# A change to a kernel

A Trainium2 kernel in raw Bass. Each change is traced through the code before it is run; then its result is given, and at the end why.

## The inputs

The reference program's inputs, by name, type and shape:

~~~text
x: float32 [16, 256, 256]
ctx_768: float32 [16, 77, 192]
mask_BxS2_bk0: bool [16, 77]
mask_BxS_bf1: bool [16, 256]
mask_BxS2_bf1: bool [16, 77]
L0_attn_W: float32 [256, 256]
L0_xattn_W_q: float32 [256, 512]
L0_xattn_W_k: float32 [192, 512]
L0_xattn_W_v: float32 [192, 512]
L0_xattn_W_o: float32 [512, 256]
L0_xattn_b_o: float32 [256]
L0_ffn_router_w: float32 [256, 8]
L0_ffn_router_b: float32 [8]
L0_ffn_W1: float32 [8, 256, 1024]
L0_ffn_b1: float32 [8, 1024]
L0_ffn_W2: float32 [8, 1024, 256]
L0_ffn_b2: float32 [8, 256]
L1_attn_ln1_g: float32 [256]
L1_attn_ln1_b: float32 [256]
L1_attn_ln2_g: float32 [256]
L1_attn_ln2_b: float32 [256]
L1_attn_time_mix_k: float32 [256]
L1_attn_time_mix_v: float32 [256]
L1_attn_time_mix_r: float32 [256]
L1_attn_time_decay: float32 [256]
L1_attn_time_first: float32 [256]
L1_attn_Wk: float32 [256, 256]
L1_attn_Wv: float32 [256, 256]
L1_attn_Wr: float32 [256, 256]
L1_attn_Wo: float32 [256, 256]
L1_attn_cmix_k: float32 [256]
L1_attn_cmix_r: float32 [256]
L1_attn_Wck: float32 [1024, 256]
L1_attn_Wcv: float32 [256, 1024]
L1_attn_Wcr: float32 [256, 256]
L1_xattn_Wq: float32 [256, 128]
L1_xattn_Wk: float32 [192, 128]
L1_xattn_Wv: float32 [192, 256]
L1_xattn_W_film_in: float32 [256, 512]
L1_xattn_b_film_in: float32 [512]
L1_xattn_W_film_out: float32 [256, 512]
L1_xattn_b_film_out: float32 [512]
L1_xattn_g_norm_in: float32 [256]
L1_xattn_b_norm_in: float32 [256]
L1_xattn_g_norm_out: float32 [256]
L1_xattn_b_norm_out: float32 [256]
L1_xattn_g_ffn: float32 [256]
L1_xattn_b_ffn: float32 [256]
L1_xattn_W1: float32 [256, 1024]
L1_xattn_b1: float32 [1024]
L1_xattn_W2: float32 [1024, 256]
L1_xattn_b2: float32 [256]
L1_xattn_log_dt: float32 [256]
L1_xattn_A_re: float32 [256, 64]
L1_xattn_A_im: float32 [256, 64]
L1_xattn_C_re: float32 [256, 64]
L1_xattn_C_im: float32 [256, 64]
L1_xattn_D_skip: float32 [256]
L1_xattn_mod_gate: float32 []
L1_ffn_weights: float32 [256, 256]
L1_ffn_scale: float32 [256]
L1_ffn_bias: float32 [256]
~~~

## The kernel

This version passes the check below. Parts that the changes do not touch are left out, as marked.

~~~python
from contextlib import ExitStack
import numpy as np
import concourse.bass as bass
from concourse import mybir
F32 = mybir.dt.float32
I32 = mybir.dt.int32
U32 = mybir.dt.uint32
U8 = mybir.dt.uint8
ALU = mybir.AluOpType
ACT = mybir.ActivationFunctionType
AX = mybir.AxisListType
P = 128
B, S, D = 16, 256, 256
KD = D // P
NT = B * S // P
# ... lines 16 to 22 left out
    engine.sem_inc(s["settled"], 1)
# ... lines 24 to 30 left out
def semaphores(nc, ctx, prefix, names):
    return groups(nc, ctx, (prefix, names))[0]
# ... lines 33 to 51 left out
        last = nc.vector.bn_stats(st[:, t, :], x)
# ... lines 53 to 56 left out
        last = nc.vector.bn_aggr(mv[:, t, :], st[:, t, :])
# ... lines 58 to 66 left out
def past(engine, sem, i):
    if i >= 0:
        engine.wait_ge(sem, i + 1)
def attention_and_router(nc, args, X, k, hot, xs_dram, chunks, cxT, cxU, sent, scattered):
    WINDOW, KEYS = 64, 192
    J, C, H, DH, E = 77, 192, 8, 64, 8
# ... lines 73 to 75 left out
    with ExitStack() as ctx:
        def sb(name, shape, dt=F32):
            return ctx.enter_context(nc.sbuf_tensor("A_" + name, shape, dt))
        def ps(name, shape):
            return ctx.enter_context(nc.psum_tensor("A_" + name, shape, F32))
# ... lines 81 to 84 left out
        rw, rb, number = sb("rw", [P, KD, E]), sb("rb", [P, E]), sb("number", [P, E])
# ... lines 86 to 119 left out
        def x_of(i):
            return X[:, 2 * i:2 * i + 2, :]
# ... lines 122 to 157 left out
        def _(pool):
# ... lines 159 to 173 left out
            def rstd(s, mv, var, out, i):
                pool.wait_ge(s["aggr"], i + 1)
                nc.gpsimd.tensor_scalar(var[:], mv[:, :, 1], EPS, None, ALU.add).then_inc(s["var"], 1)
                pool.wait_ge(s["var"], i + 1)
                nc.gpsimd.tensor_tensor(out[:], var[:], k["minus_half"][:], ALU.pow).then_inc(s["rstd"], 1)
# ... lines 179 to 212 left out
        def _(dve):
            ve = nc.vector
            def stats(s, st, mv, x, i):
                for t in range(2):
                    last = ve.bn_stats(st[:, t, :], x[:, t, :])
                last.then_inc(s["stats"], 1)
                dve.wait_ge(s["stats"], i + 1)
                for t in range(2):
                    last = ve.bn_aggr(mv[:, t, :], st[:, t, :])
                last.then_inc(s["aggr"], 1)
            def apply(s, mv, rs, x, h, i):
                dve.wait_ge(s["rstd"], i + 1)
                for t in range(2):
                    last = ve.tensor_scalar(h[:, t, :], x[:, t, :], mv[:, t, 0:1], rs[:, t:t + 1],
                                            ALU.subtract, ALU.mult)
                last.then_inc(s["h"], 1)
# ... lines 229 to 391 left out
        def _(act):
# ... lines 393 to 400 left out
            def queries(i, half):
                act.wait_ge(b[("q01", "q23")[half]], i + 1)
                ac.activation(qTB[:, 2 * half:2 * half + 2, :], p_qa[:, half, :].rearrange("p (m q) -> p m q", m=2),
                              ACT.Copy, scale=float(DH) ** -0.5).then_inc(b[("qT01", "qT23")[half]], 1)
            def queries_A(i):
                act.wait_ge(a["qp"], i + 1)
                ac.activation(qTA[:], p_qo[:], ACT.Copy).then_inc(a["qT"], 1)
# ... lines 408 to 416 left out
            def values(i):
                act.wait_ge(b["v"], i // 2 + 1)
                for parity, bank in ((0, p_out[0:J, :]), (1, p_turn[0:J].rearrange("p a b -> p (a b)"))):
                    ac.activation(v[:, parity, :], bank, ACT.Copy).then_inc(b["vcopy"], 1)
            def turned_probs_A(i):
                act.wait_ge(a["prTp"], i + 1)
                ac.activation(prTA[:], p_A[:], ACT.Copy).then_inc(a["prT"], 1)
# ... lines 424 to 441 left out
            def turned_probs_B(i, t):
                act.wait_ge(b[f"T{t}"], i + 1)
                src = p_qa if t == 0 else p_s
                ac.activation(prTB[:, :, t, :], src[0:J].rearrange("j a (c q) -> j (a c) q", q=P),
                              ACT.Copy).then_inc(b[f"prT{t}"], 1)
# ... lines 447 to 456 left out
            ac.activation(cxe[:, :, 1, :], cx[:, :, P:C], ACT.Copy).then_inc(ld["cxe"], 1)
# ... lines 458 to 492 left out
        def _(pe):
            te = nc.tensor
# ... lines 495 to 547 left out
            def scores_A(i):
                pe.wait_ge(a["qT"], i + 1)
# ... lines 550 to 589 left out
            def attend_A(i):
                pe.wait_ge(a["prT"], i + 1)
                pe.wait_ge(a["qT"], i + 1)
# ... lines 593 to 649 left out
            for n in range(B + 4):
# ... lines 651 to 656 left out
                if n == 3:
                    pe.wait_ge(ld["rw"], 32)
# ... lines 659 to 699 left out
def place_rows(nc, args, hot, place, owner, source, W2, loaded, sent, E, BLOCKS):
    with ExitStack() as ctx:
        def sb(name, shape, dt=F32):
            return ctx.enter_context(nc.sbuf_tensor("R_" + name, shape, dt))
        tot, row = sb("tot", [P, E]), sb("row", [P, NT, E])
# ... lines 705 to 709 left out
        c = semaphores(nc, ctx, "Rc", "number counts step place owner")
# ... lines 711 to 755 left out
def expert_blocks(nc, args, k, owner, source, xs_dram, ys_dram, W2, loaded, scattered, E, F, BLOCKS, X, y, ahead, lw, folded_film,
# ... lines 757 to 759 left out
    with ExitStack() as ctx:
        def sb(name, shape, dt=F32):
            return ctx.enter_context(nc.sbuf_tensor("F_" + name, shape, dt))
        def ps(name, shape):
            return ctx.enter_context(nc.psum_tensor("F_" + name, shape, F32))
        xs, b1, b2 = sb("xs", [P, XB, D]), sb("b1", [P, 2, FB]), sb("b2", [P, 2, D])
        st, mv = sb("st", [P, 6]), sb("mv", [P, 2])
        var, rstd = sb("var", [P, 1]), sb("rstd", [P, 1])
# ... lines 768 to 777 left out
        gate = sb("gate", [P, 1])
# ... lines 779 to 790 left out
        row = spare[0:1, 3840:4864]
# ... lines 792 to 810 left out
        def _(sp):
# ... lines 812 to 847 left out
            def store_film():
                sp.wait_ge(c["row"], 1)
                sp.dma_start(folded_row, row).then_inc(c["out"], 16)
                sp.wait_ge(c["fold"], 1)
                sp.dma_start(folded_film, Wvf).then_inc(c["out"], 16)
            def turn_kernel():
# ... lines 854 to 861 left out
                sp.dma_start(KT, kdram.rearrange("(k p) d -> p k d", p=P)).then_inc(c["again"], 16)
# ... lines 863 to 909 left out
        def _(pool):
            for i in range(BLOCKS):
# ... lines 912 to 914 left out
                nc.gpsimd.tensor_tensor(rstd[:], var[:], k["minus_half"][:, 0:1], ALU.pow).then_inc(s["rstd"], 1)
        @block.vector
        def _(dve):
            ve = nc.vector
            def stats(i):
                dve.wait_ge(dma[f"xs{i % XB}"], 16 * (i // XB + 1))
                ve.bn_stats(st[:], xs[:, i % XB, :]).then_inc(s["stats"], 1)
                dve.wait_ge(s["stats"], i + 1)
                ve.bn_aggr(mv[:], st[:]).then_inc(s["aggr"], 1)
            def normalise(i):
                dve.wait_ge(s["rstd"], i + 1)
# ... lines 926 to 950 left out
            def fold_row():
# ... lines 952 to 958 left out
                ve.tensor_tensor(row[:, 0:D], row[:, 0:D], g_in[0:1, :], ALU.mult).then_inc(c["row"], 1)
# ... lines 960 to 1045 left out
            def add_skip():
                dve.wait_ge(c["again"], 16)
# ... lines 1048 to 1106 left out
        def _(act):
# ... lines 1108 to 1127 left out
            def keep_film(kb):
                act.wait_ge(c["vf"], kb + 1)
                nc.scalar.activation(Wvf[:, kb, :].rearrange("p (a f) -> p a f", a=2), p_k2, ACT.Copy,
                                     scale=gate[:, 0:1]).then_inc(c["copied"], 1)
# ... lines 1132 to 1154 left out
                    last = nc.tensor.transpose(p_hT[:, kb * P:(kb + 1) * P], h[:, kb * P:(kb + 1) * P], k["ident"][:])
# ... lines 1156 to 1225 left out
def latest(engine, *users):
    for sem, i in users:
        if 0 <= i < B:
            engine.wait_ge(sem, i + 1)
            return
def mixing_and_state_space(nc, args, k, place, ys_dram, cxT, cxU, out, ahead, lw, folded_film, folded_row, spectrum_in):
    J, C, H, DH, DM = 77, 192, 4, 32, 4 * D
# ... lines 1233 to 1238 stand in the diff
    ROWS = ("L1_xattn_g_norm_out", "L1_xattn_b_norm_out", "L1_xattn_b2", "L1_ffn_bias")
    with ExitStack() as ctx:
        def sb(name, shape, dt=F32):
            return ctx.enter_context(nc.sbuf_tensor("E_" + name, shape, dt))
        def ps(name, shape):
            return ctx.enter_context(nc.psum_tensor("E_" + name, shape, F32))
        w = {"sign": sb("sign", [P, KD, D]), "scale": sb("scale", [P, D]), "Wvf": sb("Wvf", [P, 2, 4 * D]),
             "VW": sb("VW", [J + 1, 4 * D])}
        fourier = {"fwd": sb("fwd", [P, 2 * P]), "spec": sb("spec", [P, 4, D])}
        inv, Wq, Wk = sb("inv", [P, 2, P]), sb("Wq", [P, KD, P]), sb("Wk", [P, 2, P])
# ... lines 1249 to 1254 stand in the diff
        rowb = {n: sb(n, [P, D]) for n in ROWS}
        col = {n: ahead[n] for n in COLUMNS}
# ... lines 1257 to 1259 left out
        X = sb("X", [P, 2 * RING, D])
# ... lines 1261 to 1267 left out
        L1, L2, LE, L3, L4, L6 = (norm(n) for n in ("1", "2", "E", "3", "4", "6"))
        v2D, rsD, v2E, rsE = (sb(n, [P, 2]) for n in ("v2D", "rs2D", "v2E", "rs2E"))
        hD, n1D, x1 = sb("hD", [P, 2, 2, D]), sb("n1D", [P, 2, D]), sb("x1", [P, 2, D])
        mix, mixB = sb("mix", [P, 3, KD, S]), sb("mixB", [P, 2, 3, KD, S])
        cmix, cmixB = sb("cmix", [P, 2, KD, S]), sb("cmixB", [P, 2, 2, KD, S])
        diff, ex4 = sb("diff", [P, KD, S]), sb("ex4", [P, 4, KD, S])
        val, gate = sb("val", [P, KD, S]), sb("gate_", [P, KD, S])
# ... lines 1275 to 1283 left out
        am, amT = sb("am", [P, 2, J]), sb("amT", [J + 1, S])
        fo, tB = sb("fo", [P, 2, D]), sb("tB", [P, 4, D])
        tA, tC, tD = sb("tA", [P, 4, D]), u[:], x1[:]
        n3, xb = sb("n3", [P, 2, D]), sb("xb", [P, 2, D])
        ob = tB[:, 0:2]
        p_T, p_Y = ps("pT", [P, 2, 256]), ps("pY", [P, 2, 256])
        p_K, p_U, p_S = ps("pK", [P, 4, 256]), ps("pU", [P, 4, 256]), ps("pS", [P, 2, 512])
        row = {n: rowb[n][:].unsqueeze(1).to_broadcast([P, 2, D]) for n in ROWS}
        d = semaphores(nc, ctx, "D", "init cols ag1 rs1 rsD h n1 T1 mA mB mix kp vp rp diff val gate r4 r123 ppn ex "
                       "num den inv rw state op x1 ag2 rs2 n2 xx1")
# ... lines 1294 to 1300 stand in the diff
        block = ctx.enter_context(nc.Block())
# ... lines 1302 to 1307 stand in the diff
            return p_U[:].rearrange("p q d -> p (q d)").rearrange("p (a f) -> p a f", a=2) if b % 2 else p_S[:]
        @block.sync
        def _(sp):
# ... lines 1311 to 1334 left out
            def load_context(j):
                if j >= 2:
                    sp.wait_ge(e["fp1"], j - 1)
                sp.dma_start(VW[j % 2][0:J, :], vw_dram[j % 2, J * (j // 2):J * (j // 2) + J]).then_inc(cw[f"vw{j % 2}"], 16)
# ... lines 1339 to 1344 left out
            load_context(0)
            load_context(1)
# ... lines 1347 to 1358 stand in the diff
            steps = 0
            def chained(instruction):
                nonlocal steps
                steps += 1
                instruction.then_inc(step["pool"], 1)
# ... lines 1364 to 1370 stand in the diff
                        out=X[:, n % (2 * RING), :], out_offset=None, in_=ys_dram,
                        in_offset=bass.IndirectOffsetOnAxis(ap=place[:, n:n + 1].bitcast(U32), axis=0)
                    ).then_inc(fet[f"x{t % RING}"], 16)
            def rstd(aggr, L, sem, i, users):
                pool.wait_ge(aggr, i + 1)
                for user in users:
                    past(pool, user, i - 1)
                chained(g.tensor_scalar(L["var"][:], L["mv"][:, :, 1], EPS, None, ALU.add))
                chained(g.tensor_scalar(L["nm"][:], L["mv"][:, :, 0], -1.0, None, ALU.mult))
                settled()
                chained(g.tensor_tensor(L["rs"][:], L["var"][:], k["minus_half"][:], ALU.pow))
                settled()
                g.tensor_tensor(L["nmr"][:], L["nm"][:], L["rs"][:], ALU.mult).then_inc(sem, 1)
# ... lines 1384 to 1400 left out
            def state(t):
# ... lines 1402 to 1411 left out
                g.tensor_tensor(aa[:], aa[:], ex4[:, 3], ALU.add).then_inc(d["state"], 1)
            def add_norm_bias(i):
                pool.wait_ge(e["h"], i + 1)
                pool.wait_ge(e["agE"], i + 1)
                g.tensor_tensor(x_of(i), x_of(i), row["L1_xattn_b_norm_out"], ALU.add).then_inc(f["Xb"], 1)
            def add_b2(i):
                pool.wait_ge(e["xt"], i + 1)
                past(pool, f["x"], i - 1)
                g.tensor_tensor(xb[:], fo[:], row["L1_xattn_b2"], ALU.add).then_inc(e["xb"], 1)
            def add_x1(t):
                pool.wait_ge(d["x1"], t + 1)
                pool.wait_ge(d["h"], t + 1)
                g.tensor_tensor(x_of(t), x_of(t), x1[:], ALU.add).then_inc(d["xx1"], 1)
# ... lines 1425 to 1430 stand in the diff
            g.memset(pp[:], -1e38).then_inc(d["init"], 1)
# ... lines 1432 to 1436 left out
            g.memset(amT[64:J + 1, :], 1.0).then_inc(d["init"], 1)
# ... lines 1438 to 1442 left out
                pool.wait_ge(d["init"], 7 + hd)
# ... lines 1444 to 1470 stand in the diff
        def _(dve):
            v = nc.vector
            steps = 0
            def chained(instruction):
                nonlocal steps
                steps += 1
                instruction.then_inc(step["dve"], 1)
            def settled():
                dve.wait_ge(step["dve"], steps)
            def stats(L, x, sem):
                for a in range(2):
                    last = v.bn_stats(L["st"][:, a, :], x[:, a, :])
                chained(last)
                settled()
                for a in range(2):
                    last = v.bn_aggr(L["mv"][:, a, :], L["st"][:, a, :])
                last.then_inc(sem, 1)
# ... lines 1488 to 1507 left out
            def stats_1(t):
                dve.wait_ge(fet[f"x{t % RING}"], 32 * (t // RING + 1))
                past(dve, d["rsD"], t - 1)
                stats(L1, x_of(t), d["ag1"])
            def add_mix(t):
                dve.wait_ge(d["mA"], t + 1)
                past(dve, d["mB"], t - 1)
                v.tensor_tensor(mix[:], mix[:], mixB[:, (t + 1) % 2], ALU.add).then_inc(d["mix"], 1)
            def difference(t):
# ... lines 1517 to 1519 left out
                v.tensor_tensor(diff[:], pp[:], p_K[:, 0:2], ALU.subtract).then_inc(d["diff"], 1)
            def new_maximum(t):
                dve.wait_ge(d["r4"], t + 1)
                dve.wait_ge(d["diff"], t + 1)
                v.tensor_tensor(pp[:], p_K[:, 0:2], ex4[:, 3], ALU.add).then_inc(d["ppn"], 1)
            def numerator(t):
# ... lines 1526 to 1529 left out
                v.tensor_tensor(num[:], ex4[:, 0], aa[:], ALU.mult).then_inc(d["num"], 1)
# ... lines 1531 to 1534 left out
            def denominator(t):
                settled()
                v.tensor_tensor(ex4[:, 0], ex4[:, 0], ex4[:, 1], ALU.add).then_inc(d["den"], 1)
            def invert(t):
                dve.wait_ge(d["den"], t + 1)
                v.reciprocal(ex4[:, 0], ex4[:, 0]).then_inc(d["inv"], 1)
            def gated(t):
# ... lines 1542 to 1544 left out
                dve.wait_ge(d["gate"], t + 1)
                v.scalar_tensor_tensor(out=num[:], in0=gate[:], scalar=1.0, in1=num[:], op0=ALU.add,
                                       op1=ALU.mult).then_inc(d["rw"], 1)
            def residual(t):
# ... lines 1549 to 1551 left out
                v.scalar_tensor_tensor(out=x1[:], in0=p_Y[:], scalar=0.5, in1=hD[:, t % 2], op0=ALU.mult,
                                       op1=ALU.add).then_inc(d["x1"], 1)
                dve.wait_ge(d["x1"], t + 1)
# ... lines 1555 to 1571 left out
            def keys(j):
                past(dve, e["sc"], j - 1)
                chained(v.tensor_scalar(vbias[:], vmask[:, j, :], 1.0, 1e30, ALU.subtract, ALU.mult))
                dve.wait_ge(e["qT"], j + 1)
# ... lines 1576 to 1616 left out
            def film(j, t):
# ... lines 1618 to 1620 left out
                chained(v.tensor_tensor(u[:, t, :], u[:, t, :], p_S[:, 0, 0:D], ALU.mult))
                settled()
                v.tensor_tensor(u[:, t, :], u[:, t, :], p_S[:, 0, D:2 * D], ALU.add).then_inc(e["u"], 1)
                dve.wait_ge(e[f"fo{t}"], j + 1)
                v.tensor_tensor(hE[:, j % 2, t, :], hE[:, j % 2, t, :], p_S[:, 1, D:2 * D], ALU.add).then_inc(e["hs"], 1)
            def spectrum(i):
# ... lines 1627 to 1633 stand in the diff
                    v.tensor_tensor(dst, p_U[:], fourier["spec"][:, part:part + 1, :].to_broadcast([P, 4, D]), ALU.mult)
                for part, dst in ((2, tC), (3, tD)):
# ... lines 1636 to 1638 left out
                if i >= LAST:
                    dve.wait_ge(e["tAB"], i + 1)
                    chained(v.tensor_tensor(tB[:, 2:4], tB[:, 2:4], tD, ALU.add))
                    chained(v.tensor_tensor(tA[:, 2:4], tA[:, 2:4], tC, ALU.add))
                    settled()
# ... lines 1644 to 1654 left out
            def add_network(p):
                dve.wait_ge(e["ffp"], 2 * p + 2)
                dve.wait_ge(e["xb"], p + 1)
                v.tensor_tensor(xb[:], p_Y[:], xb[:], ALU.add).then_inc(f["xf"], 1)
                dve.wait_ge(f["xf"], p + 1)
                stats(L4, xb, f["ag4"])
            def norm_out(p):
                dve.wait_ge(f["rs4"], p + 1)
                dve.wait_ge(f["Xb"], p + 1)
                gO = rowb["L1_xattn_g_norm_out"]
                for a in range(2):
                    chained(v.scalar_tensor_tensor(out=xb[:, a, :], in0=xb[:, a, :], scalar=L4["mv"][:, a, 0:1], in1=gO[:],
                                                   op0=ALU.subtract, op1=ALU.mult))
                for a in range(2):
                    dve.wait_ge(step["dve"], steps - 1 + a)
# ... lines 1670 to 1677 stand in the diff
                    dve.wait_ge(f["out"], 16 * p)
                v.tensor_tensor(ob, p_U[:, 2:4], row["L1_ffn_bias"], ALU.add).then_inc(f["z"], 1)
            def bounded(p):
                dve.wait_ge(f["z"], p + 1)
                chained(v.tensor_scalar(ob, ob, 100.0, -100.0, ALU.min, ALU.max))
                settled()
                v.tensor_tensor(ob, ob, x_of(p), ALU.add).then_inc(f["ob"], 1)
            def sign_and_scale():
                sign = w["sign"][:]
# ... lines 1687 to 1691 left out
                v.tensor_tensor(sign, sign, w["scale"][:].unsqueeze(1).to_broadcast([P, KD, D]),
                                ALU.mult).then_inc(f["sign"], 1)
# ... lines 1694 to 1699 left out
            for n in range(B + 4):
                t, c, j, i, p = n, n - 1, n - 2, n - 3, n - 4
                if n == 1:
                    dve.wait_ge(d["init"], 10)
# ... lines 1704 to 1717 stand in the diff
                    scores(j)
                if 0 <= c < B:
# ... lines 1720 to 1734 stand in the diff
                    gated(t)
                if 0 <= c < B:
# ... lines 1737 to 1744 left out
                    average(j)
                if t + 2 < B:
# ... lines 1747 to 1754 stand in the diff
                    keys(c)
        @block.scalar
        def _(act):
            a_ = nc.scalar
            steps = 0
            def chained(instruction):
                nonlocal steps
                steps += 1
                instruction.then_inc(step["act"], 1)
            def settled():
                act.wait_ge(step["act"], steps)
            def apply(L, x, y, sem):
                for a in range(2):
                    last = a_.activation(y[:, a, :], x[:, a, :], ACT.Identity, bias=L["nmr"][:, a:a + 1],
                                         scale=L["rs"][:, a:a + 1])
                last.then_inc(sem, 1)
            def again(h, y, r, sem):
# ... lines 1772 to 1802 left out
            def values(t):
# ... lines 1804 to 1806 left out
                a_.activation(val[:], p_K[:, 2:4], ACT.Copy).then_inc(d["val"], 1)
            def gates(t):
                act.wait_ge(d["rp"], t + 1)
                a_.activation(gate[:], p_Y[:], ACT.Tanh, scale=0.5).then_inc(d["gate"], 1)
# ... lines 1811 to 1823 left out
            def exps_D(t):
# ... lines 1825 to 1827 left out
                a_.activation(ex4[:], ex4[:], ACT.Exp, scale=-1.0).then_inc(d["ex"], 1)
# ... lines 1829 to 1832 left out
            def gate_channel(t):
                act.wait_ge(z["rr"], t + 1)
                past(act, z["x"], t - 1)
                a_.activation(gate2[:], p_Y[:], ACT.Tanh, scale=0.5).then_inc(z["gate2"], 1)
# ... lines 1837 to 1840 left out
            def square(t, half):
# ... lines 1842 to 1844 left out
                a_.activation(part, part, ACT.Square).then_inc(z[f"kk{half}"], 1)
# ... lines 1846 to 1855 left out
            def turned(sem, to, i):
                act.wait_ge(sem, i + 1)
                a_.activation(xT[:], p_T[:], ACT.Copy).then_inc(to, 1)
            def queries(j):
                act.wait_ge(e["qk"], j + 1)
                past(act, e["kTz"], j - 1)
                a_.activation(qkT[:], p_T[:].rearrange("p a q -> p (a q)")[:, 0:S + J], ACT.Copy).then_inc(e["qT"], 1)
# ... lines 1863 to 1869 left out
            def keep_context(*batches):
                for b in batches:
# ... lines 1872 to 1875 left out
                    a_.activation(held[0:count, b % 2, :].rearrange("j (a f) -> j a f", a=2), context_bank(b)[0:count],
                                  ACT.Copy).then_inc(e["vc"], 1)
            def average(j):
# ... lines 1879 to 1881 left out
                a_.activation(amT[0:J, :], p_T[0:J, 0, :], ACT.Copy).then_inc(e["amT"], 1)
            def film(j, t):
                past(act, e["xb"], j - 1)
                act.wait_ge(e[f"fp{t}"], j + 1)
                a_.activation(fo[:, t, :], p_S[:, 1, 0:D], ACT.Copy).then_inc(e[f"fo{t}"], 1)
# ... lines 1887 to 1895 left out
            def gelu(i, half):
                for bank in range(2):
                    act.wait_ge(e[f"gp{half}{bank}"], i + 1)
                    for q in (2 * bank, 2 * bank + 1):
                        fb = 4 * half + q
                        last = a_.activation(hid[:, fb, :], p_U[:, q, :], ACT.Gelu, bias=b1[:, fb:fb + 1])
                    last.then_inc(e[f"g{half}{bank}"], 1)
            def h_6(p):
                act.wait_ge(f["rs6"], p + 1)
# ... lines 1905 to 1910 stand in the diff
            n_1(0)
            act.wait_ge(d["cols"], 2)
# ... lines 1913 to 1916 left out
            for n in range(B + 4):
# ... lines 1918 to 1924 left out
                    gates(t)
                    falls(t)
# ... lines 1927 to 1938 stand in the diff
                if t + 1 < B:
# ... lines 1940 to 1956 left out
                if 0 <= i < B:
                    turned_3(i)
# ... lines 1959 to 1967 stand in the diff
                    average(j)
                if t < B:
# ... lines 1970 to 1985 left out
        def _(pe):
            te = nc.tensor
            def turn(x):
                for a in range(2):
                    for kb in range(KD):
                        last = te.transpose(p_T[:, kb, a * P:(a + 1) * P], x[:, a, kb * P:(kb + 1) * P], k["ident"][:])
                return last
            def rows_times(x, W, to):
                for a in range(2):
                    for kb in range(KD):
                        last = te.matmul(to[:, a, :], x[:, kb, a * P:(a + 1) * P], W[:, kb, :],
                                         start=kb == 0, stop=kb == KD - 1)
# ... lines 1998 to 2004 stand in the diff
                    for kb in range(KD):
                        last = te.matmul(to[:, o, :], Wkvr[:, m, kb, o * P:(o + 1) * P], mix[:, m, kb, :],
                                         start=kb == 0, stop=kb == KD - 1)
                return last
            def keys_D(n, t):
                pe.wait_ge(d["mix"], t + 1)
                latest(pe, (z["rl10"], n - 2), (d["ppn"], n - 1))
                mixed(0, p_K[:, 0:2]).then_inc(d["kp"], 1)
            def values_D(n, t):
                latest(pe, (z["rl11"], n - 2), (d["val"], n - 1))
                mixed(1, p_K[:, 2:4]).then_inc(d["vp"], 1)
# ... lines 2016 to 2018 left out
            def out_product(n, t):
                pe.wait_ge(d["rw"], t + 1)
                latest(pe, (z["g2"], n - 1), (d["gate"], n))
                rows_times(num, Wo, p_Y).then_inc(d["op"], 1)
# ... lines 2023 to 2026 left out
            def receptance(n, c):
                pe.wait_ge(z["cmix"], c + 1)
                latest(pe, (d["gate"], n), (f["xf"], n - 4), (d["x1"], n - 1))
                rows_times(cmix[:, 1], Wcr, p_Y).then_inc(z["rr"], 1)
            def channel(n, c, half):
                for bank in range(2):
                    if half:
                        pe.wait_ge(z[f"rl0{bank}"], c + 1)
# ... lines 2035 to 2041 left out
                    last.then_inc(z[f"kkp{half}{bank}"], 1)
# ... lines 2043 to 2056 left out
            def queries_keys(j):
# ... lines 2058 to 2062 left out
                te.matmul(p_T[:, 1, 0:J], Wk[rows, 1, :], cxU[rows, j % 2, j // 2, :], start=False, stop=True).then_inc(e["qk"], 1)
            def scores(j):
                pe.wait_ge(e["qT"], j + 1)
# ... lines 2066 to 2092 left out
            def film(j, t):
                if t == 0:
                    pe.wait_ge(e["amT"], j + 1)
# ... lines 2096 to 2110 left out
            def inverse(n, i):
                pe.wait_ge(e["Y"], 2 * i + 2)
                latest(pe, (z["gate2"], n - 1), (d["gate"], n), (f["xf"], n - 4))
                for a in range(2):
                    for part in range(2):
                        last = te.matmul(p_Y[:, a, :], inv[:, part, :], tA[:, 2 * a + part, :],
                                         start=part == 0, stop=part == 1)
# ... lines 2118 to 2124 stand in the diff
                    pe.wait_ge(e["n3T"], i + 1)
                    pe.wait_ge(e["tAB"], i + 1)
# ... lines 2127 to 2133 stand in the diff
                        for kb in range(KD):
                            last = te.matmul(p_U[:, q, :], W1[:, kb, fb * P:(fb + 1) * P], xT[:, kb, :],
                                             start=kb == 0, stop=kb == KD - 1)
                    last.then_inc(e[f"gp{half}{bank}"], 1)
            def network(n, i, a, first, end):
                if a == 0:
                    latest(pe, (d["x1"], n), (z["g2"], n - 1), (e["Yr"], n - 3))
                for fb in range(first, end):
                    if a == 0 and fb % 2 == 0:
                        pe.wait_ge(e[f"g{fb // 4}{fb // 2 % 2}"], i + 1)
                    last = te.matmul(p_Y[:, a, :], hid[:, fb, a * P:(a + 1) * P], W2[:, fb, :],
# ... lines 2145 to 2147 left out
            def turn_6(n, p):
                pe.wait_ge(f["h6"], p + 1)
                latest(pe, (z["cB"], n - 1), (e["qT"], n - 2), (e["amT"], n - 3), (e["n3T"], n - 4))
                turn(n3).then_inc(f["T6"], 1)
            def project(n, p):
# ... lines 2153 to 2158 stand in the diff
            pe.wait_ge(lw["kvr"], 48)
            for n in range(B + 4):
# ... lines 2161 to 2164 left out
                if n == 4:
                    pe.wait_ge(f["sign"], 1)
# ... lines 2167 to 2175 left out
                    receptance_D(n, t)
                if n == 0:
# ... lines 2178 to 2195 stand in the diff
                if n == 1:
                    context(8)
# ... lines 2198 to 2209 left out
                    out_product(n, t)
                if n == 0:
# ... lines 2212 to 2225 stand in the diff
                    film(j, 0)
# ... lines 2227 to 2230 left out
def build(nc, args, out):
    E, F = 8, 1024
    BLOCKS = (B * S + E * (P - 1)) // P
    FB = F // P
    with ExitStack() as ctx:
        def sb(name, shape, dt=F32):
            return ctx.enter_context(nc.sbuf_tensor(name, shape, dt))
        k = {"ident": sb("ident", [P, P]), "zero": sb("zero", [P, P]), "minus_half": sb("minus_half", [P, 2])}
# ... lines 2239 to 2244 left out
        lw = semaphores(nc, ctx, "Lw", "kvr columns masks rows first second third")
# ... lines 2246 to 2250 left out
        with ExitStack() as early:
# ... lines 2252 to 2255 left out
            sent = {"ones": early.enter_context(nc.sbuf_tensor("C_ones", [P, P], F32)),
                    "seen": seen,
                    "rank": early.enter_context(nc.sbuf_tensor("C_rank", [P, NT], F32))}
            loaded = list(semaphores(nc, early, "C", " ".join(f"w{e}" for e in range(E))).values())
            scattered = semaphores(nc, early, "Cx", "scattered")["scattered"]
# ... lines 2261 to 2298 left out
~~~

## The check

Each version is built for the chip and then run in the instruction-level simulator with its race detector on. The run must end, and the outputs must be finite and agree with the reference within bounds. A version can fail by a data race, a semaphore race, a deadlock, NaN or inf, wrong values, a read of memory that it has not written, or a refusal by the build. The simulator fills memory that was never written with NaN and refuses most reads of bytes that still belong to an earlier tile.

## Change 1, to the kernel above

~~~diff
--- before.py
+++ after.py
@@ -1233,6 +1233,7 @@
     FB = DM // P
     RING = 8
     LAST = B - 3
+    HELD = 4
     ROWS_OF_PARITY = B // 2 * J
     TILES = 2 * -(-ROWS_OF_PARITY // P)
     TAKEN = float(np.float32(-3e38))
@@ -1249,6 +1250,7 @@
         W1, W2 = sb("W1", [P, KD, DM]), sb("W2", [P, FB, D])
         held = W2[:].rearrange("p f d -> p (f d)").rearrange("p (s f) -> p s f", s=2)
         VW = (w["VW"][:], w["Wvf"][0:J + 1, 0, :])
+        held_x = nc.dram_tensor("held_x", (RING - HELD, S, D), F32).ap()
         vw_dram = nc.dram_tensor("context_film", (2, ROWS_OF_PARITY, 4 * D), F32).ap()
         Wkvr, Wo = ahead["Wkvr"], sb("Wo", [P, KD, D])
         Wck, Wcv, Wcr = sb("Wck", [P, KD, DM]), sb("Wcv", [P, FB, D]), sb("Wcr", [P, KD, D])
@@ -1294,7 +1296,8 @@
         z = semaphores(nc, ctx, "Dc", "T2 cA cB cmix rr gate2 kkp00 kkp01 kkp10 kkp11 rl00 rl01 rl10 rl11 kk0 kk1 vv0 vv g2 x")
         e = semaphores(nc, ctx, "E", "agE rsE rsE2 h n1 Th hT qk qT kTz scp sc nmx ex am amp amT vcp vc fp0 fp1 u hs "
                        "fo0 fo1 Up tAB Y yp Yr xt ag3 rs3 n3 T3 n3T gp00 gp01 gp10 gp11 g00 g01 g10 g11 ffp xb")
-        f = semaphores(nc, ctx, "Ef", "sign xf ag4 rs4 Xb x ag6 rs6 h6 T6 h6T zp z ob out")
+        f = semaphores(nc, ctx, "Ef", "sign xf ag4 rs4 Xb x ag6 rs6 h6 T6 h6T zp z ob out "
+                       "spilled4 spilled5 spilled6 spilled7 again out0 out1 out2 out3")
         step = semaphores(nc, ctx, "Es", "dve pool act masks")
         cw = semaphores(nc, ctx, "Ec", "kept0 kept1 vw0 vw1 wide")
         fet = semaphores(nc, ctx, "Ex", " ".join(f"x{n}" for n in range(RING)))
@@ -1302,6 +1305,14 @@
         def x_of(t):
             a = 2 * (t % RING)
             return X[:, a:a + 2, :]
+        def last_x(q):
+            return x_of(q) if q >= RING else mixB[:, (q - HELD) // 3, (q - HELD) % 3]
+        def last_h(q):
+            return hD[:, q % 2]
+        def last_hT(q):
+            return (val, gate)[q % 2]
+        def last_out(q):
+            return ex4[:, q % 4]
         def context_rows(b):
             return slice(P * (b // 2), min(P * (b // 2) + P, ROWS_OF_PARITY))
         def context_bank(b):
@@ -1347,12 +1358,26 @@
             sp.dma_start(W2[:], args["L1_xattn_W2"].rearrange("(k p) o -> p k o", p=P)).then_inc(cw["wide"], 16)
             load_context(2)
             load_context(3)
-            for p in range(B):
-                sp.wait_ge(f["ob"], p + 1)
-                sp.dma_start(out[p].rearrange("(s p) d -> p s d", p=P), ob).then_inc(f["out"], 16)
-                if p + 4 < B:
-                    load_context(p + 4)
-            sp.wait_ge(f["out"], 16 * B)
+            for p in range(B - 4):
+                if p < HELD:
+                    sp.wait_ge(f["ob"], p + 1)
+                    sp.dma_start(out[p].rearrange("(s p) d -> p s d", p=P), ob).then_inc(f["out"], 16)
+                elif p < RING:
+                    sp.wait_ge(f["x"], p + 1)
+                    sp.dma_start(held_x[p - HELD].rearrange("(s p) d -> p s d", p=P), x_of(p)).then_inc(f[f"spilled{p}"], 16)
+                load_context(p + 4)
+            for q in range(HELD, RING):
+                sp.wait_ge(f[f"spilled{q}"], 16)
+            sp.wait_ge(d["mix"], B)
+            sp.wait_ge(d["mB"], B)
+            for q in range(HELD, RING):
+                sp.dma_start(last_x(q), held_x[q - HELD].rearrange("(s p) d -> p s d", p=P)).then_inc(f["again"], 16)
+            for q in range(HELD, B):
+                sp.wait_ge(f["ob"], q + 1)
+                sp.dma_start(out[q].rearrange("(s p) d -> p s d", p=P), last_out(q)).then_inc(f[f"out{q % 4}"], 16)
+            sp.wait_ge(f["out"], 16 * HELD)
+            for m in range(4):
+                sp.wait_ge(f[f"out{m}"], 16 * ((B - HELD) // 4))
         @block.gpsimd
         def _(pool):
             g = nc.gpsimd
@@ -1364,7 +1389,10 @@
             def settled():
                 pool.wait_ge(step["pool"], steps)
             def gather(t):
-                past(pool, f["ob"], t - RING)
+                if t - RING < HELD:
+                    past(pool, f["ob"], t - RING)
+                else:
+                    pool.wait_ge(f[f"spilled{t - RING}"], 16)
                 for a in range(2):
                     n = 2 * t + a
                     g.indirect_dma_start(
@@ -1425,6 +1453,8 @@
             def first(t):
                 rstd(d["ag1"], L1, d["rs1"], t, (d["h"],))
                 twice(L1, v2D, rsD, d["rsD"], t, (d["n1"],))
+            def last_rstd(q):
+                rstd(f["ag6"], L6, f["rs6"], q, (f["h6"],))
             gather(0)
             for x in (aa[:], bb[:], mixB[:, 1]):
                 g.memset(x, 0.0).then_inc(d["init"], 1)
@@ -1444,27 +1474,46 @@
             first(1)
             for n in range(B + 4):
                 t, c, i, p = n, n - 1, n - 3, n - 4
+                if n == B + 3:
+                    last_rstd(B - 2)
                 if 0 <= p < B:
                     rstd(f["ag4"], L4, f["rs4"], p, (f["x"],))
                 if n + 3 < B:
                     gather(n + 3)
-                if 0 <= p < B:
-                    rstd(f["ag6"], L6, f["rs6"], p, (f["h6"],))
+                if 0 <= p < HELD:
+                    last_rstd(p)
+                if n == B + 1:
+                    last_rstd(6)
+                if n == B + 2:
+                    last_rstd(8)
+                if n == B + 3:
+                    last_rstd(B - 1)
                 if 0 <= i < LAST:
                     spectrum(i)
                 if 0 <= i < B:
                     rstd(e["ag3"], L3, e["rs3"], i, (e["n3"],))
+                if n == B + 2:
+                    last_rstd(9)
                 if t < B:
                     state(t)
                 if 0 <= i < B:
                     add_norm_bias(i)
                     add_b2(i)
+                if n == B:
+                    last_rstd(4)
+                if n == B + 1:
+                    last_rstd(7)
+                if n == B + 2:
+                    for q in range(10, 14):
+                        last_rstd(q)
                 if 0 <= c < B:
                     rstd(e["agE"], LE, e["rsE"], c, (e["h"],))
                     twice(LE, v2E, rsE, e["rsE2"], c, (e["n1"],))
                 if t < B:
                     rstd(d["ag2"], L2, d["rs2"], t, (d["n2"],))
                     add_x1(t)
+                if n == B:
+                    last_rstd(5)
                 if t + 2 < B:
                     first(t + 2)
         @block.vector
@@ -1627,7 +1676,7 @@
                 dve.wait_ge(e["Up"], i + 1)
                 past(dve, e["yp"], i - 1)
                 if i >= 2:
-                    dve.wait_ge(f["out"], 16 * (i - 1))
+                    dve.wait_ge(f["out"], 16 * min(i - 1, HELD))
                 past(dve, d["xx1"], min(i + 2, B - 1))
                 past(dve, d["n2"], min(i + 2, B - 1))
                 for part, dst in ((0, tA[:]), (1, tB[:])):
@@ -1670,8 +1719,29 @@
                     last = v.scalar_tensor_tensor(out=x_of(p)[:, a, :], in0=xb[:, a, :], scalar=L4["rs"][:, a:a + 1],
                                                   in1=x_of(p)[:, a, :], op0=ALU.mult, op1=ALU.add)
                 last.then_inc(f["x"], 1)
-                dve.wait_ge(f["x"], p + 1)
-                stats(L6, x_of(p), f["ag6"])
+            def last_stats(q):
+                dve.wait_ge(f["x"], q + 1)
+                past(dve, f["rs6"], q - 1)
+                if HELD <= q < RING:
+                    dve.wait_ge(f["again"], 16 * (RING - HELD))
+                stats(L6, x_of(q) if q < HELD else last_x(q), f["ag6"])
+            def last_output(q):
+                dve.wait_ge(f["zp"], q + 1)
+                if q < HELD + 4:
+                    dve.wait_ge(d["state"], B)
+                    dve.wait_ge(d["rw"], B)
+                else:
+                    dve.wait_ge(f[f"out{q % 4}"], 16 * ((q - HELD) // 4))
+                y = last_out(q)
+                v.tensor_tensor(y, p_K[:, 2:4], row["L1_ffn_bias"], ALU.add).then_inc(f["z"], 1)
+                dve.wait_ge(f["z"], q + 1)
+                chained(v.tensor_scalar(y, y, 100.0, -100.0, ALU.min, ALU.max))
+                settled()
+                v.tensor_tensor(y, y, last_x(q), ALU.add).then_inc(f["ob"], 1)
+            def last_step(q):
+                if q - 3 >= HELD:
+                    last_output(q - 3)
+                last_stats(q)
             def output(p):
                 dve.wait_ge(f["zp"], p + 1)
                 if p:
@@ -1704,14 +1774,25 @@
                 if n == 3:
                     sign_and_scale()
                     dve.wait_ge(lw["third"], 64)
+                if n == B + 3:
+                    last_output(11)
+                    last_stats(14)
                 if 0 <= p < B:
                     add_network(p)
+                if n == B + 3:
+                    last_output(12)
                 if 0 <= i < B:
                     film(i, 1)
                 if t < B:
                     difference(t)
                 if 0 <= p < B:
                     norm_out(p)
+                if 0 <= p < HELD:
+                    last_stats(p)
+                if n == B + 3:
+                    last_stats(15)
+                    for q in (13, 14, 15):
+                        last_output(q)
                 if t < B:
                     new_maximum(t)
                 if 0 <= j < B:
@@ -1720,15 +1801,24 @@
                     add_channel_mix(c)
                 if 0 <= i < B:
                     spectrum(i)
+                if n == B + 1:
+                    last_step(6)
+                if n == B + 2:
+                    last_step(8)
                 if 0 <= j < B:
                     take(j, 0)
                     take(j, 1)
                 if 0 <= i < B:
                     scale_out(i)
+                if n == B + 2:
+                    for q in range(9, 14):
+                        last_step(q)
                 if t < B:
                     numerator(t)
-                if 0 <= p < B:
+                if 0 <= p < HELD:
                     output(p)
+                if n == B:
+                    last_step(4)
                 if t < B:
                     denominator(t)
                     invert(t)
@@ -1747,8 +1837,12 @@
                     stats_1(t + 2)
                 if t + 1 < B:
                     add_mix(t + 1)
-                if 0 <= p < B:
+                if 0 <= p < HELD:
                     bounded(p)
+                if n == B:
+                    last_step(5)
+                if n == B + 1:
+                    last_step(7)
                 if 0 <= j < B:
                     film(j, 0)
                 if 0 <= c < B:
@@ -1905,6 +1999,26 @@
                 past(act, e["T3"], p)
                 past(act, f["T6"], p - 1)
                 apply(L6, x_of(p), n3, f["h6"])
+            def last_turned(q):
+                act.wait_ge(f["T6"], q + 1)
+                if q < HELD + 2:
+                    act.wait_ge(d["state"], B)
+                    act.wait_ge(d["rw"], B)
+                else:
+                    act.wait_ge(f["zp"], q - 1)
+                a_.activation(last_hT(q)[:], p_K[:, 0:2], ACT.Copy).then_inc(f["h6T"], 1)
+            def last_norm(q):
+                act.wait_ge(f["rs6"], q + 1)
+                if q < HELD + 2:
+                    act.wait_ge(d["x1"], B)
+                else:
+                    act.wait_ge(f["T6"], q - 1)
+                apply(L6, last_x(q), last_h(q), f["h6"])
+            def last_step(q):
+                if q - 2 >= HELD:
+                    last_turned(q - 2)
+                if q - 1 >= HELD:
+                    last_norm(q - 1)
             act.wait_ge(lw["columns"], 16 * (len(COLUMNS) + 3))
             a_.activation(decay[:], col["time_decay"][:], ACT.Exp).then_inc(d["cols"], 1)
             h_1(0)
@@ -1927,12 +2041,25 @@
                 if 0 <= c < B:
                     channel_mixes_B(c)
                     gate_channel(c)
-                if 0 <= p < B:
+                if 0 <= p < HELD:
                     h_6(p)
+                if n == B + 1:
+                    last_step(6)
+                if n == B + 2:
+                    last_step(8)
+                    last_step(9)
+                if n == B + 3:
+                    last_turned(12)
+                    last_norm(13)
+                    last_turned(13)
+                    last_norm(14)
+                    last_turned(14)
+                    last_norm(15)
+                    last_turned(15)
                 if 0 <= c < B:
                     rectify(c, 0, 0)
                     rectify(c, 0, 1)
-                if 0 <= p < B:
+                if 0 <= p < HELD:
                     turned(f["T6"], f["h6T"], p)
                 if t < B:
                     exps_D(t)
@@ -1959,9 +2086,18 @@
                 if 0 <= j < B:
                     exps_E(j)
                     n_E(j)
+                if n == B + 2:
+                    last_step(10)
                 if 0 <= i < B:
                     gelu(i, 0)
                     gelu(i, 1)
+                if n == B:
+                    last_step(5)
+                if n == B + 1:
+                    last_step(7)
+                if n == B + 2:
+                    for q in (11, 12, 13):
+                        last_step(q)
                 if 0 <= c < B:
                     h_E(c)
                 if 0 <= j < B:
@@ -1998,7 +2134,7 @@
                 return last
             def turn_1(n, t):
                 pe.wait_ge(d["n1"], t + 1)
-                latest(pe, (f["h6T"], n - 4), (z["cB"], n - 1), (d["mB"], n))
+                latest(pe, (f["h6T"], n - 4 if n - 4 < HELD else -1), (z["cB"], n - 1), (d["mB"], n))
                 turn(n1D).then_inc(d["T1"], 1)
             def mixed(m, to):
                 for o in range(KD):
@@ -2118,7 +2254,7 @@
                 last.then_inc(e["yp"], 1)
             def turn_3(n, i):
                 pe.wait_ge(e["n3"], i + 1)
-                latest(pe, (d["mB"], n + 1), (f["h6T"], n - 4), (z["cB"], n - 1))
+                latest(pe, (d["mB"], n + 1), (z["cB"], n - 1), (e["qT"], n - 2), (e["amT"], n - 3))
                 turn(n3).then_inc(e["T3"], 1)
             def hidden(i, half):
                 if not half:
@@ -2127,7 +2263,7 @@
                 for bank in range(2):
                     if half:
                         pe.wait_ge(e[f"g0{bank}"], i + 1)
-                    elif bank:
+                    elif bank and i - 1 < HELD:
                         past(pe, f["z"], i - 1)
                     for q in (2 * bank, 2 * bank + 1):
                         fb = 4 * half + q
@@ -2153,6 +2289,28 @@
                 pe.wait_ge(f["h6T"], p + 1)
                 latest(pe, (e["tAB"], n - 3), (e["g11"], n - 4))
                 rows_times(xT, w["sign"], p_U[:, 2:4]).then_inc(f["zp"], 1)
+            def last_turn(q):
+                pe.wait_ge(f["h6"], q + 1)
+                if q == HELD:
+                    pe.wait_ge(z["rl10"], B)
+                else:
+                    pe.wait_ge(f["h6T"], q)
+                for a in range(2):
+                    for kb in range(KD):
+                        last = te.transpose(p_K[:, kb, a * P:(a + 1) * P], last_h(q)[:, a, kb * P:(kb + 1) * P], k["ident"][:])
+                last.then_inc(f["T6"], 1)
+            def last_project(q):
+                pe.wait_ge(f["h6T"], q + 1)
+                if q == HELD:
+                    pe.wait_ge(z["rl11"], B)
+                else:
+                    pe.wait_ge(f["z"], q)
+                rows_times(last_hT(q), w["sign"], p_K[:, 2:4]).then_inc(f["zp"], 1)
+            def last_step(q):
+                if q - 2 >= HELD:
+                    last_project(q - 2)
+                if q - 1 >= HELD:
+                    last_turn(q - 1)
             pe.wait_ge(lw["second"], 16)
             context(0, 1)
             turn_1(-1, 0)
@@ -2178,18 +2336,24 @@
                     context(2, 3)
                 if 0 <= i < B:
                     forward(i)
+                if n == B + 1:
+                    last_step(6)
+                if n == B + 2:
+                    last_step(8)
                 if 0 <= c < B:
                     receptance(n, c)
                     channel(n, c, 0)
-                if 0 <= p < B:
+                if 0 <= p < HELD:
                     turn_6(n, p)
                 if 0 <= c < B:
                     channel(n, c, 1)
                 if 0 <= i < B:
                     inverse(n, i)
+                if n == B + 2:
+                    last_step(9)
                 if t + 1 < B:
                     turn_1(n, t + 1)
-                if 0 <= p < B:
+                if 0 <= p < HELD:
                     project(n, p)
                 if n == 0:
                     context(4, 5)
@@ -2212,14 +2376,34 @@
                     context(6, 7)
                 if n == 1:
                     context(9)
+                if n == B + 2:
+                    last_step(10)
                 if 0 <= i < B:
                     hidden(i, 1)
+                    if n == B + 2:
+                        last_step(11)
                     network(n, i, 0, 0, FB)
+                    if n == B + 2:
+                        last_step(12)
                     network(n, i, 1, 0, FB // 2)
                 if 0 <= j < B:
                     turn_average(n, j)
                 if 0 <= i < B:
                     network(n, i, 1, FB // 2, FB)
+                if n == B:
+                    last_step(5)
+                if n == B + 1:
+                    last_step(7)
+                if n == B + 2:
+                    last_step(13)
+                if n == B + 3:
+                    last_project(12)
+                    last_turn(13)
+                    last_project(13)
+                    last_turn(14)
+                    last_project(14)
+                    last_turn(15)
+                    last_project(15)
                 if 0 <= c < B:
                     turn_E(n, c)
                 if 0 <= j < B:
~~~

### Trace

1. The hunks in order:
- `HELD = 4`, and DRAM `held_x` of shape (4, 256, 256).
- Nine new names in the `Ef` semaphore group.
- Aliases: `last_x` (q 4..7 in `mixB`, from 8 in `X`), `last_h` in `hD`, `last_hT` in `val`/`gate`, `last_out` in `ex4`.
- SP: outputs 0..3 as before, spills of tiles 4..7, reload into `mixB`, then twelve outputs.
- Pool: `gather` waits on spills, and `last_rstd` is placed by n.
- DVE: `spectrum` waits `min(i - 1, HELD)`; `last_stats` and `last_output` are new.
- ACT: `last_norm`, `last_turned`.
- PE: new lists in `turn_1` and `turn_3`, a narrower z wait in `hidden`, and `last_turn`/`last_project` in p_K.

2. Resources. SBUF does not grow. The groups D, Dc, E, Ef, Es, Ec, Ex and Lw give 32+20+46+24+4+5+8+8 = 147 semaphores, against the 256 on the core, of which some are reserved. Nine more is a small addition. Shapes: `mixB[:, a, b]`, `hD[:, a]`, `val`, `gate` and `ex4[:, a]` are all [128, 2, 256]. DMA touches only SBUF and DRAM; Pool gets no PSUM operand.

3. Can a gather overwrite a tile still needed? `gather(8)` waits ob>=1 and `gather(11)` ob>=4. `gather(12)`, at Pool n=9, waits spilled4>=16. SP issues that spill after x>=5, which DVE reaches at n=8 in `norm_out(4)`. After f["x"], the only reader of slot 4 is the spill. `gather(15)` at n=12 waits spilled7, with x>=8 from n=11. Each spill has its own semaphore, and 16 means landed data.

4. Does SP stall before it spills? Its p=3 trip needs fp1>=6 for `load_context(7)`, film 5 at n=7. At p=4 it spills, then `load_context(8)` needs fp1>=7, film 6 at n=8. The p=11 trip loads context 15 after fp1>=14, before n=16. No spill or context load is stranded.

5. Reload. q=4,5,6,7 map to `mixB` (0,0), (0,1), (0,2), (1,0). The last reader is `add_mix(15)`, covered by `d["mix"] >= 16`; the last ACT write is covered by `d["mB"] >= 16`. `keys_D(15)` and `turn_3` at n=14 already need those same counts, so they are reached. All four spills are awaited before `held_x` is read. The four reloads share `again`, but every consumer waits for 64, the total, so partial completions cannot satisfy it.

6. p_T after the old turns leave. For n>=8 `turn_1` skips h6T and takes cB(n-1), the reader that `turn_6` used to wait for. `turn_3` at n=15 and 16 takes cB(14) and cB(15); at n=17 qT(15); at n=18 amT(15). This matches the retirement order in the `turn_6` list. The exact place of `turn_3` is in left-out lines.

7. Removed `hidden` wait. With i=4, z(3) is still awaited. From i=5, `project(i - 1)` no longer writes `p_U[:, 2:4]`, and e["tAB"] covers the spectrum reads. `ob` inside tB is last written by output 3; `spectrum` waits out>=64 from i=5.

8. p_K. `last_turn(4)` writes bank 0 after rl10>=16, and `last_project(4)` writes bank 1 after rl11>=16. Next, `last_turn(5)` waits h6T>=5, so ACT has read bank 0. `last_project(5)` waits z>=5, so DVE has read bank 1. The two halves are separate 2 KiB banks, so no collision or cleared group follows. The printed p_K users are over by then.

9. Reused SBUF. `last_norm(4)` and (5) wait x1>=16, the residual reads of `hD`. `last_norm(6)` waits T6>=5, so turn 4 is done. `last_turned(4)` and (5) wait state and rw at 16; `last_turned(6)` waits zp>=5, so project 4 has read `val`. Output 4 waits the same two totals. Output 8 reuses `ex4[:, 0]` after out0>=16, output 12 after out0>=32. SP ends at 48 on each, three DMAs apiece.

10. L6 statistics. `last_stats(q)` waits rs6>=q before rewriting mv. `rstd` waits h6>=q before rewriting rs and nmr. Each single buffer is closed by its own consumer.

11. Deadlock at n=16? DVE stats 4, Pool rstd 4, ACT norm 4, PE turn 4 form a line. DVE stats 5 needs rs6>=5, already posted. Pool does rsE(15) before rstd 5, so `h_E(15)` can follow. Nothing loops.

12. n=17. PE step 6 projects 4 (h6T>=5) and turns 5 (h6>=6). DVE step 7 outputs 4 after zp>=5, posting z=5. PE step 7 then projects 5 and turns 6, whose h6>=7 needs Pool rstd 6 and DVE stats 6; both precede it. DVE film(15,0) follows, and PE has passed step 7 by then.

13. n=18 is tightest. PE step 8 needs z>=6 from DVE step 8, which follows spectrum(15), whose Up comes from forward(15), ahead of PE step 8. PE step 9 needs z>=7 from DVE step 9, after scale_out(15); inverse(15) precedes PE step 9. PE step 10 feeds zp=9 to DVE step 11. ACT step 10 precedes gelu(15), matching PE step 10 before `hidden(15, 1)`. PE step 11 needs h6T>=10, from ACT after gelu(15,1); hidden(15,1) is already issued. Steps 12 and 13 repeat this with z>=10 and 11. Pool rstd 10 needs ag6>=11 from DVE step 10 and h6>=10 from ACT step 10.

14. n=19. Pool rstd 14 needs stats 14 (DVE first) and h6>=14 (ACT norm 13). Pool then serves rs4(15) for `norm_out(15)`, giving x=16 and stats 15. DVE output 12 before it needs zp>=13, which PE posts from h6T>=13 and z>=12. Outputs 13..15 drain in turn.

15. Could an unseen line still wait for an old count? `turned_3`, `forward` and `scale_out` have left-out bodies. A wait there on zp or z for tile i-1 would hang from i=5. For xT no such wait is needed if project precedes `turn_3` on PE, since the Trainium skill's TensorE page has MATMULs complete in program order. No printed line holds such a wait.

16. Weighing. No printed line gives a race or cycle. The riskiest new access is the reload into `mixB`, closed by `sp.wait_ge(d["mix"], B)`, `sp.wait_ge(d["mB"], B)` and DVE's wait for 64 on `again`. The remaining risk is a stale wait in left-out code, which would show as a deadlock. The version is expected to pass.

Verdict before the run: it passes the check (chance of passing: 77 in 100).

### Result

The version passed the check. It also gave the right result on a Trainium2 chip.

## Why change 1 passed

A near version failed with a semaphore race:

~~~text
SemaphoreRace: SP (I-12908) increments semaphore 220:Ef_spilled from 16 to 32 and is not ordered after Pool (I-13754)'s wait for it >= 16, which can be met by SP (I-12904) (incremented it to 16) and also by this update: on hardware the wait may pass after either.
~~~

From that version to this one:

~~~diff
--- before.py
+++ after.py
@@ -1298,5 +1298,5 @@
                        "fo0 fo1 Up tAB Y yp Yr xt ag3 rs3 n3 T3 n3T gp00 gp01 gp10 gp11 g00 g01 g10 g11 ffp xb")
         f = semaphores(nc, ctx, "Ef", "sign xf ag4 rs4 Xb x ag6 rs6 h6 T6 h6T zp z ob out "
-                       "spilled again out0 out1 out2 out3")
+                       "spilled4 spilled5 spilled6 spilled7 again out0 out1 out2 out3")
         step = semaphores(nc, ctx, "Es", "dve pool act masks")
         cw = semaphores(nc, ctx, "Ec", "kept0 kept1 vw0 vw1 wide")
@@ -1365,7 +1365,8 @@
                 elif p < RING:
                     sp.wait_ge(f["x"], p + 1)
-                    sp.dma_start(held_x[p - HELD].rearrange("(s p) d -> p s d", p=P), x_of(p)).then_inc(f["spilled"], 16)
+                    sp.dma_start(held_x[p - HELD].rearrange("(s p) d -> p s d", p=P), x_of(p)).then_inc(f[f"spilled{p}"], 16)
                 load_context(p + 4)
-            sp.wait_ge(f["spilled"], 16 * (RING - HELD))
+            for q in range(HELD, RING):
+                sp.wait_ge(f[f"spilled{q}"], 16)
             sp.wait_ge(d["mix"], B)
             sp.wait_ge(d["mB"], B)
@@ -1392,5 +1393,5 @@
                     past(pool, f["ob"], t - RING)
                 else:
-                    pool.wait_ge(f["spilled"], 16 * (t - RING - HELD + 1))
+                    pool.wait_ge(f[f"spilled{t - RING}"], 16)
                 for a in range(2):
                     n = 2 * t + a
~~~

The delicate place is the hand-over of slots 4 to 7. SP stores tile p to `held_x`, and Pool then gathers tile p + 8 into the same bytes. Pool needs proof that this particular store has landed. `.then_inc(f[f"spilled{p}"], 16)` and `pool.wait_ge(f[f"spilled{t - RING}"], 16)` give it: one DMA per semaphore, so 16 has one possible source.

The near version put all four stores on one `spilled`. SP issues the next store after `f["x"]` and a context load, and nothing makes it follow Pool's wait or the completion of the store which that wait counts. The message says so: the update from 16 to 32 is not ordered after Pool's wait for 16, which either update could meet. The instructions are likely the stores of tiles 4 and 5 and the wait in `gather(12)`; the message gives ids only.

The deciding rule stands in the message. The Trainium skill's DMA page agrees: two DMAs in flight on one semaphore can fill a count before the first has fully landed. Here a gather could then overwrite rows still being read for the store; that outcome was not run.

Sharing remains safe on `again`, because its consumer waits for 64, the total of four reloads. On `out0` to `out3`, `dve.wait_ge(f[f"out{q % 4}"], 16 * ((q - HELD) // 4))` comes before the `ob` increment that releases the next store on that semaphore.

The trace in hindsight. The forecast was right. Step 3 decided it, with "Each spill has its own semaphore, and 16 means landed data"; step 5 closed the shared `again` by its total of 64, and step 9 covered the output semaphores. Step 2 miscounts one group: `Lw` is built from seven names, not eight, so its sum is 146, not 147; nothing else rested on it. Step 4 places the `fp1` counts by iteration, but the lines that increment `fp1` are left out. Steps 6 and 15 also rested on unseen lines: the place of `turn_3` and the bodies of `turned_3`, `forward` and `scale_out`. The pass settles step 15's doubt about a stale wait, since no hang occurred in the simulator, and the chip run also ended with the right result.

To carry over. When a change adds several DMAs that may be in flight together and a consumer that needs each one separately, check that each partial wait has a semaphore whose later increments are ordered after that wait or after the increments that it counts; without that order, one shared count is enough only where the consumer waits for the total.
